# A change to a kernel

A Trainium2 kernel in Tile for eight cores. Each change is traced through the code before it is run; then its result is given, and at the end why.

## The inputs

From the reference program:

~~~python
kernel_name = 'mk_xattn_ffn_d1_seqx_r8_2c07eb'
~~~

The reference program's inputs, by name, type and shape, before any split over the cores:

~~~text
x: bfloat16 [16, 56, 256]
ctx_512: bfloat16 [16, 1500, 64]
L0_xattn_Wq: bfloat16 [256, 256]
L0_xattn_Wkv_expand: bfloat16 [512, 64]
L0_xattn_Wout: bfloat16 [256, 256]
L0_ffn_w_gate: bfloat16 [1024, 256]
L0_ffn_w_up: bfloat16 [1024, 256]
L0_ffn_w_down: bfloat16 [256, 1024]
~~~

## The kernel

This version passes the check below.

~~~python
import numpy as np
import ml_dtypes
from concourse import mybir
import concourse.bass as bass
import concourse.tile as tile
BF = mybir.dt.bfloat16
F32 = mybir.dt.float32
F16 = mybir.dt.float16
ALU = mybir.AluOpType
ACTF = mybir.ActivationFunctionType
AX = mybir.AxisListType
EPS = 1e-5
NEG = -1.0e30
R16 = 1536.0
RBF = 192.0
C_ID = 0
C_MASK = C_ID + 128
C_HB = C_MASK + 56
C_VB = C_HB + 2
C_EP = C_VB + 2
C_N = 256
def _consts():
    bf = ml_dtypes.bfloat16
    c = np.zeros((128, C_N), np.float32)
    c[:, C_ID:C_ID + 128] = np.eye(128)
    for b in range(2):
        for q in range(56):
            c[64 * b + q, C_MASK + q + 1:C_MASK + 56] = NEG
    p = np.arange(128)
    for h in range(2):
        c[:, C_HB + h] = (p % 32) // 16 == h
    for hh in range(2):
        c[:, C_VB + hh] = p // 64 == hh
    rest = 16.0 * np.sqrt(EPS)
    for r in range(3):
        part = float(np.float32(rest).astype(bf))
        c[r, C_EP] = part
        rest -= part
    return c.astype(bf)
def input_shard_spec():
    c = ("core_a", "core_b", "hbm")
    return {"x": (c, None, None), "ctx_512": (c, None, None),
            "L0_ffn_w_gate": (c, None), "L0_ffn_w_up": (c, None), "L0_ffn_w_down": (None, c)}
def kernel(tc, ins, outs):
    nc = tc.nc
    table = nc.inline_tensor(_consts())
    E = mybir.EngineType
    with (
        tc.sbuf_pool(name="sb", bufs=1) as sb,
        tc.tile_pool(name="psum", bufs=1, space=bass.MemoryType.PSUM) as psum,
        tc.manual_schedule(engines={E.PE, E.DVE, E.Activation, E.Pool}),
    ):
        _Kernel(tc, nc, ins, outs[0], table, sb, psum).run()
class _Kernel:
    def __init__(self, tc, nc, ins, out, table, sb, psum):
        self.tc, self.nc, self.ins, self.out, self.table = tc, nc, ins, out, table
        self.sb, self.psum = sb, psum
        self.n = 0
    def S(self, shape, dt, name=None):
        self.n += 1
        return self.sb.tile(shape, dt, name=name or f"t{self.n}")
    def P(self, bank, dt=F32):
        self.n += 1
        return self.psum.tile([128, 512 if dt == F32 else 1024], dt, name=f"p{bank}_{self.n}", tag=f"bank{bank}")
    def run(self):
        tc, nc, ins, S, P = self.tc, self.nc, self.ins, self.S, self.P
        x, ctx = ins["x"], ins["ctx_512"]
        wq_d, wkv_d, wo_d = ins["L0_xattn_Wq"], ins["L0_xattn_Wkv_expand"], ins["L0_xattn_Wout"]
        wg_d, wu_d, wd_d = ins["L0_ffn_w_gate"], ins["L0_ffn_w_up"], ins["L0_ffn_w_down"]
        cst = S([128, C_N], BF, "cst")
        xp = S([112, 256], BF, "xp")
        cx = S([56, 2, 64], BF, "cx")
        wq = S([128, 2, 256], BF, "wq")
        wkv = S([128, 4, 64], BF, "wkv")
        wo = S([128, 2, 256], BF, "wo")
        wsh = [S([128, 256], BF, f"wsh{i}") for i in range(3)]
        nc.sync.dma_start(out=xp[:], in_=x.rearrange("b s f -> (b s) f"))
        nc.scalar.dma_start(out=cst[:], in_=self.table[:, :])
        nc.sync.dma_start(out=wkv[:], in_=wkv_d.rearrange("(p a) i -> p a i", a=4))
        nc.sync.dma_start(out=wq[:], in_=wq_d.rearrange("(a p) i -> p a i", p=128))
        nc.gpsimd.dma_start(out=cx[:], in_=ctx[:, 0:56, :].rearrange("b k l -> k b l"))
        nc.gpsimd.dma_start(out=wsh[0][:], in_=wg_d[:, :])
        nc.gpsimd.dma_start(out=wsh[1][:], in_=wu_d[:, :])
        nc.gpsimd.dma_start(out=wsh[2][:].rearrange("p (a i) -> p a i", a=2), in_=wd_d.rearrange("(p a) i -> p a i", a=2))
        nc.gpsimd.dma_start(out=wo[:], in_=wo_d.rearrange("(a p) i -> p a i", p=128))
        self.loaded = (cst, xp, cx, wq, wkv, wo, wsh)
        every = [S([128, 8, 256], BF, f"every{c}") for c in range(4)]
        sums = S([128, 9, 3], F32, "sums")
        wall = [S([128, 8, 256], BF, f"wall{i}") for i in range(3)]
        self.shared = (*every, sums, *wall)
        with tc.collective(replica_groups=[list(range(8))], sems=8,
                           shared_outs=[*(t[:] for t in every + wall), sums[:, 0:8]]) as cl:
            self.body(cl)
    def body(self, cl):
        tc, nc, S, P = self.tc, self.nc, self.S, self.P
        cst, xp, cx, wq, wkv, wo, wsh = self.loaded
        every, (sums, *wall) = self.shared[0:4], self.shared[4:]
        ident = cst[:, C_ID:C_ID + 128]
        i112 = ident[0:112, 0:112]
        wz = S([128, 512], BF, "wz")
        nc.vector.memset(wz[:], 0.0)
        ctxT = S([128, 2, 2, 64], BF, "ctxT")
        nc.vector.memset(ctxT[:], 0.0)
        ones = S([128, 128], BF, "ones")
        nc.vector.memset(ones[:], 1.0)
        shf = S([112, 128], F32, "shf")
        nc.vector.memset(shf[:], 0.0)
        onesf = S([128, 128], F32, "onesf")
        nc.vector.memset(onesf[:], 1.0 / 262144.0)
        nc.vector.memset(sums[:, 8, :], EPS * 2048.0)
        neg = S([128, 128], BF, "neg")
        nc.vector.memset(neg[:], -R16)
        wkT = S([128, 2, 128], BF, "wkT")
        nc.vector.memset(wkT[64:128], 0.0)
        ct = S([128, 2, 258], BF, "ct")
        nc.vector.memset(ct[:], -1.0 / 256.0)
        nc.vector.memset(ct[:, :, 256:257], 0.0)
        nc.vector.memset(ct[:, :, 257:258], 1.0 / 256.0)
        xrT = S([128, 2, 2, 64], BF, "xrT")
        nc.vector.memset(xrT[:], 0.0)
        vb = S([128, 2, 8, 34], BF, "vb")
        e = S([128, 16, 64], BF, "e")
        nc.vector.memset(e[:, :, 56:64], 0.0)
        wvT = S([128, 4, 64], BF, "wvT")
        nc.vector.memset(wvT[64:128], 0.0)
        half = S([128, 1], F32, "half")
        nc.gpsimd.memset(half[:], -0.5)
        mone = S([128, 3], F32, "mone")
        nc.gpsimd.memset(mone[:], -1.0)
        bneg = S([128, 1], F32, "bneg")
        nc.gpsimd.memset(bneg[:], -RBF)
        bpos = S([128, 1], F32, "bpos")
        nc.gpsimd.memset(bpos[:], R16)
        for b in range(2):
            nc.gpsimd.tensor_copy(out=shf[:, 64 * b:64 * b + 56], in_=cst[0:112, C_ID + 56 * b:C_ID + 56 * b + 56])
        sc = [P(g) for g in range(4)]
        def busy(t, count, n=512):
            for _ in range(count):
                nc.tensor.matmul(t[:, 0:n], lhsT=wz[:, 0:128], rhs=wz[:, 0:n], start=True, stop=True, skip_group_check=True)
        for g in (0, 1, 2, 3, 3):
            busy(sc[g], 1)
        busy(sc[3], 1, 128)
        st = S([112, 6], F32)
        nc.vector.bn_stats(out=st[:], in_=xp[:])
        mv = S([112, 2], F32)
        nc.vector.bn_aggr(out=mv[:], in_=st[:])
        xc = S([112, 256], BF, "xc")
        nc.vector.tensor_scalar(out=xc[:], in0=xp[:], scalar1=mv[:, 0:1], scalar2=None, op0=ALU.subtract)
        vr = S([112, 1], F32)
        nc.gpsimd.tensor_scalar(out=vr[:], in0=mv[:, 1:2], scalar1=16.0, scalar2=16.0 * EPS, op0=ALU.mult, op1=ALU.add)
        rs0 = S([112, 1], F32)
        nc.gpsimd.tensor_tensor(out=rs0[:], in0=vr[:], in1=half[0:112, :], op=ALU.pow)
        for k in range(2):
            nc.gpsimd.tensor_scalar(out=ct[:, k, k * 128:(k + 1) * 128], in0=ident, scalar1=1.0, scalar2=-1.0 / 256.0,
                                    op0=ALU.mult, op1=ALU.add)
        idf = S([128, 128], F16, "idf")
        nc.gpsimd.tensor_copy(out=idf[:], in_=ident)
        asum = S([128, 3], F32, "asum")
        junk = S([128, 256], BF, "junk")
        xT = S([128, 2, 112], BF, "xT")
        wqT = S([128, 2, 2, 128], BF, "wqT")
        kTm = S([128, 2, 2, 112], BF, "kTm")
        qT = S([128, 2, 112], BF, "qT")
        rs1 = S([128, 1], F32, "rs1")
        woT = S([128, 2, 258], BF, "woT")
        nmax = S([128, 4, 4], BF, "nmax")
        ws = S([128, 3], F32, "ws")
        wi = S([128, 3], F32, "wi")
        eT = S([128, 4, 2, 128], BF, "eT")
        wr = [S([128, 256], BF, f"wr{i}") for i in range(3)]
        wt = [S([128, 256], BF, f"wt{i}") for i in range(3)]
        oN = [S([128, 8, 16], BF, f"oN{gg}") for gg in range(2)]
        oT = [S([128, 128], BF, f"oT{gg}") for gg in range(2)]
        rS = [S([128, 4, 2], F32, f"rS{gg}") for gg in range(2)]
        mask_b = cst[:, None, C_MASK:C_MASK + 56].to_broadcast([128, 4, 56])
        t_ = {}
        def s3(g):
            return sc[g][:, 0:224].rearrange("p (h k) -> p h k", h=4)
        def abs_sum(i):
            if i == 2:
                nc.vector.tensor_reduce(out=asum[:, i:i + 1], in_=wsh[i][:], axis=AX.X, op=ALU.add, apply_absolute_value=True)
                return
            nc.scalar.activation(out=junk[:], in_=wsh[i][:], func=ACTF.Abs, accum_out=asum[:, i:i + 1])
        def send_sums():
            inc = cl.remote_dma_broadcast_einops(sums[:, 0:8], asum[:], remote_sem=cl.sems[0], repeat="R p f -> S p R f")
            cl.wait_inc(cl.sems[0], inc, acquire=[sums[:, 0:8]])
        def cx_T():
            t_["cx"] = p = P(4, BF)
            for b in range(2):
                nc.tensor.transpose(p[0:64, b * 64:b * 64 + 56], cx[:, b, :], ident[0:56, 0:56])
        def cx_copy():
            nc.scalar.copy(out=ctxT[0:64, :, :, 0:56],
                           in_=t_["cx"][0:64, 0:128].rearrange("p (b k) -> p b k", b=2)[:, :, None, 0:56].to_broadcast([64, 2, 2, 56]))
        def kv_T(v):
            t_["kv", v] = p = P(6 + v, BF)
            for a in range(4):
                nc.tensor.transpose(p[0:64, a * 64:(a + 1) * 64], wkv[64 * v:64 * v + 64, a, :], ident[64 * v:64 * v + 64, 64 * v:64 * v + 64])
        def wk_copy(o):
            nc.vector.tensor_copy(out=wkT[0:64, o].rearrange("l (g p a) -> l a g p", g=4, a=4),
                                  in_=t_["kv", 0][0:64, 0:256].rearrange("l (a g o p) -> l o a g p", a=4, g=4, o=2)[:, o])
        def wv_copy():
            nc.vector.tensor_copy(out=wvT[0:64], in_=t_["kv", 1][0:64, 0:256].rearrange("l (a p) -> l a p", a=4))
        def x_T():
            t_["x"] = p = P(5, BF)
            for k in range(2):
                nc.tensor.transpose(p[:, k * 112:(k + 1) * 112], xc[:, k * 128:(k + 1) * 128], i112)
        def x_copy():
            nc.scalar.copy(out=xT[:], in_=t_["x"][:, 0:224].rearrange("p (a b) -> p a b", a=2))
        def wq_T(k):
            t_["wq", k] = p = P((7, 4)[k], BF)
            for a in range(2):
                nc.tensor.transpose(p[:, a * 128:(a + 1) * 128], wq[:, a, k * 128:(k + 1) * 128], ident)
        def wq_copy(k):
            (nc.vector.tensor_copy, nc.scalar.copy)[k](out=wqT[:, k].rearrange("l o (g r) -> l o g r", g=4),
                                  in_=t_["wq", k][:, 0:256].rearrange("l (g o r) -> l o g r", g=4, o=2))
        def k_mm():
            t_["k"] = p = P(6)
            for o in range(2):
                nc.tensor.matmul(p[:, o * 112:(o + 1) * 112].rearrange("p (b k) -> p b k", b=2),
                                 lhsT=wkT[:, o], rhs=ctxT[:, :, 0, 0:56], start=True, stop=True)
        def k_mask(o):
            nc.vector.tensor_tensor(out=kTm[:, o], in0=t_["k"][:, None, o * 112:(o + 1) * 112].to_broadcast([128, 2, 112]),
                                    in1=cst[:, C_HB:C_HB + 2, None].to_broadcast([128, 2, 112]), op=ALU.mult)
        def mask_mm(g):
            nc.tensor.matmul(s3(g), lhsT=ident, rhs=mask_b, start=True, stop=False, skip_group_check=True)
        def mask_copy(g, copy):
            copy(out=s3(g), in_=mask_b)
        def q_mm(k):
            if k == 0:
                t_["q"] = P(5)
            for o in range(2):
                nc.tensor.matmul(t_["q"][:, o * 112:(o + 1) * 112], lhsT=wqT[:, k, o], rhs=xT[:, k, :],
                                 start=(k == 0 and o == 0), stop=(k == 1), skip_group_check=True)
        def q_copy():
            nc.scalar.copy(out=qT[:], in_=t_["q"][:, 0:224].rearrange("p (a b) -> p a b", a=2))
        def rs_mm():
            t_["rs"] = p = P(5)
            nc.tensor.matmul(p[:, 0:1], lhsT=shf[:], rhs=rs0[:], start=True, stop=True)
        def rs_copy():
            nc.scalar.copy(out=rs1[:], in_=t_["rs"][:, 0:1])
        def qk():
            for g in range(4):
                for o in range(2):
                    for b in range(2):
                        nc.tensor.matmul(s3(g)[64 * b:64 * b + 56, 2 * o:2 * o + 2, :],
                                         lhsT=qT[32 * g:32 * g + 32, o, 56 * b:56 * b + 56],
                                         rhs=kTm[32 * g:32 * g + 32, o, :, 56 * b:56 * b + 56],
                                         start=False, stop=False, skip_group_check=True, tile_position=(32 * g, 64 * b))
        def row_max(g):
            nc.vector.tensor_reduce(out=nmax[:, g, :], in_=s3(g), axis=AX.X, op=ALU.max, negate=True)
        def max_mm(g):
            nc.tensor.matmul(s3(g), lhsT=ident, rhs=nmax[:, g, :, None].to_broadcast([128, 4, 56]),
                             start=False, stop=True, skip_group_check=True)
        def exp(g):
            nc.scalar.activation(out=e[:, 4 * g:4 * g + 4, 0:56], in_=s3(g), func=ACTF.Exp, scale=rs1[:])
        def v_mm(b):
            if b == 0:
                t_["v"] = P(7)
            nc.tensor.matmul(t_["v"][:, b * 256:(b + 1) * 256].rearrange("m (p a) -> m p a", a=4),
                             lhsT=ctxT[:, b].rearrange("p a b -> p (a b)"),
                             rhs=wvT[:].rearrange("l a p -> l p a"), start=True, stop=True)
        def v_copy(t, copy):
            copy(
                out=vb[64 * t:64 * t + 64, :, :, 16 * t:16 * t + 16].rearrange("p b h d -> p (b h) d"),
                in_=t_["v"][64 * t:64 * t + 64, :].rearrange("p (g t d) -> p g t d", t=2, d=16)[:, :, t, :])
        def xr_T():
            t_["xr"] = p = P(4, BF)
            for a in range(2):
                nc.tensor.transpose(p[:, a * 112:(a + 1) * 112], xp[:, a * 128:(a + 1) * 128], i112)
        def xr_copy():
            nc.scalar.copy(out=xrT[:, :, :, 0:56].rearrange("p a b k -> p (a b) k"),
                           in_=t_["xr"][:, 0:224].rearrange("p (a b) -> p a b", a=4))
        def wo_mm(k):
            t_["wo", k] = p = P((6, 4)[k])
            for a in range(2):
                nc.tensor.matmul(p[:, 0:258], lhsT=wo[:, a, k * 128:(k + 1) * 128],
                                 rhs=ct[:, a, :], start=(a == 0), stop=(a == 1))
        def wo_copy(k):
            nc.scalar.copy(out=woT[:, k, :], in_=t_["wo", k][:, 0:258])
        def res_init(d):
            t_["px", d] = px = P((7, 5)[d])
            for k in range(2):
                nc.tensor.matmul(px[:, 0:258], lhsT=xrT[:, k].rearrange("p a b -> p (a b)"), rhs=ct[:, k, :],
                                 start=(k == 0), stop=False, skip_group_check=True)
            nc.tensor.matmul(px[:, 256:257], lhsT=ones[:], rhs=cst[:, C_EP:C_EP + 1], start=False, stop=False, skip_group_check=True)
        def res_add(gg, d):
            nc.tensor.matmul(t_["px", d][:, 0:258], lhsT=oT[gg][:], rhs=woT[:, gg, :], start=False, stop=(gg == 1),
                             skip_group_check=True)
        def w_mean_mm():
            t_["sw"] = p = P(5)
            nc.tensor.matmul(p[:, 0:27], lhsT=onesf[:], rhs=sums[:].rearrange("p r f -> p (r f)"), start=True, stop=True)
        def w_scale():
            nc.vector.tensor_reduce(out=ws[:], in_=t_["sw"][:, 0:27].rearrange("p (r f) -> p f r", f=3), axis=AX.X, op=ALU.add)
        def w_inv():
            nc.gpsimd.tensor_tensor(out=wi[:], in0=ws[:], in1=mone[:], op=ALU.pow)
        def w_round(i, eng):
            eng.tensor_scalar(out=wr[i][:], in0=wsh[i][:], scalar1=wi[:, i:i + 1], scalar2=RBF, op0=ALU.mult, op1=ALU.add)
        def w_T(i):
            if i != 1:
                t_["w", i] = P(i, BF)
            p = t_["w", i - i % 2]
            for k in range(2):
                nc.tensor.transpose(p[:, (i % 2) * 256 + k * 128:(i % 2) * 256 + (k + 1) * 128], wr[i][:, k * 128:(k + 1) * 128], ident)
        def w_sign(i):
            if i == 2:
                o = wt[i][:].rearrange("l (p a) -> l a p", a=2)
                p = t_["w", 2][:, 0:256].rearrange("l (a p) -> l a p", a=2)
            else:
                o = wt[i][:].rearrange("l (a p) -> l a p", p=64)
                p = t_["w", 0][:, 0:512].rearrange("l (a c p) -> l a c p", c=2, p=64)[:, :, i, :]
            nc.scalar.activation(out=o, in_=p, func=ACTF.Sign, bias=bneg[:])
        def w_send(i):
            inc = cl.remote_dma_broadcast_einops(wall[i][:], wt[i][:], remote_sem=cl.sems[1 + i], repeat="R p f -> S p R f")
            cl.wait_inc(cl.sems[1 + i], inc, acquire=[wall[i][:]])
        def e_T(g, bank):
            t_["e", g] = p = P(bank, BF)
            for o in range(2):
                nc.tensor.transpose(p[:, o * 128:(o + 1) * 128],
                                    e[:, 4 * g + 2 * o:4 * g + 2 * o + 2, :].rearrange("p a b -> p (a b)"), ident)
        def e_copy(g):
            nc.vector.tensor_copy(out=eT[:, g], in_=t_["e", g][:, 0:256].rearrange("p (a b) -> p a b", a=2))
        def e_T2():
            t_["e", 0] = p = P(0, BF)
            for g in range(2):
                for o in range(2):
                    nc.tensor.transpose(p[:, (2 * g + o) * 128:(2 * g + o + 1) * 128],
                                        e[:, 4 * g + 2 * o:4 * g + 2 * o + 2, :].rearrange("p a b -> p (a b)"), ident)
        def e_copy2():
            nc.vector.tensor_copy(out=eT[:, 0:2].rearrange("p a b c -> p (a b) c"),
                                  in_=t_["e", 0][:, 0:512].rearrange("p (a b) -> p a b", a=4))
        def av(gg):
            p = P((3, 6)[gg])
            t_["av", gg] = po3 = p[:, 0:136].rearrange("p (h t) -> p h t", h=4)
            for j in range(2):
                for o in range(2):
                    g = 2 * gg + j
                    for b in range(2):
                        nc.tensor.matmul(po3[64 * b:64 * b + 64, j * 2 + o, :], lhsT=eT[:, g, o, 64 * b:64 * b + 64],
                                         rhs=vb[:, b, 2 * g + o, :], start=True, stop=True, skip_group_check=True)
        def av_inv(gg):
            nc.vector.reciprocal(out=rS[gg][:], in_=t_["av", gg][:, :, 32:34])
        def av_norm(gg):
            nc.vector.tensor_tensor(out=oN[gg][:].rearrange("p (h t) d -> p h t d", h=4),
                                    in0=t_["av", gg][:, :, 0:32].rearrange("p h (t d) -> p h t d", t=2),
                                    in1=rS[gg][:, :, :, None].to_broadcast([128, 4, 2, 16]), op=ALU.mult)
        def o_T(gg):
            t_["o", gg] = p = P((4, 1)[gg], BF)
            nc.tensor.transpose(p[:, 0:128], oN[gg][:].rearrange("p h d -> p (h d)"), ident)
        def o_copy(gg):
            nc.vector.tensor_copy(out=oT[gg][:], in_=t_["o", gg][:, 0:128])
        sq = S([128, 257], BF, "sq")
        v2 = S([128, 1], F32)
        sde = S([128, 1], F32)
        def square():
            nc.scalar.activation(out=sq[:], in_=t_["px", 1][:, 0:257], func=ACTF.Square, scale=1.0 / 16.0, accum_out=v2[:])
            nc.scalar.activation(out=sde[:], in_=v2[:], func=ACTF.Sqrt, scale=EPS * EPS)
        def pads():
            nc.gpsimd.memset(vb[:], 0.0)
            nc.gpsimd.tensor_copy(out=vb[:, :, :, 32:34].rearrange("p b h t -> p (b h) t"),
                                  in_=cst[:, None, C_VB:C_VB + 2].to_broadcast([128, 16, 2]))
        vcopy = nc.vector.tensor_copy
        nc.scalar.preload_act_table(ACTF.Exp)
        mask_copy(0, nc.scalar.copy), mask_copy(1, nc.scalar.copy), mask_copy(2, vcopy)
        cx_T(), cx_copy(), kv_T(0), x_T()
        wk_copy(0), wk_copy(1), x_copy()
        wq_T(0), wq_copy(0), wq_T(1), wq_copy(1)
        k_mm()
        k_mask(0), k_mask(1)
        abs_sum(0)
        q_mm(0), q_mm(1), q_copy()
        mask_mm(3), kv_T(1)
        abs_sum(1), abs_sum(2), send_sums(), pads()
        wv_copy()
        qk()
        rs_mm(), rs_copy(), xr_T(), xr_copy()
        wo_mm(0)
        row_max(0), max_mm(0)
        row_max(1)
        v_mm(0), v_mm(1), max_mm(1)
        w_mean_mm()
        row_max(2), max_mm(2)
        wo_mm(1)
        row_max(3), max_mm(3)
        w_scale(), w_inv(), v_copy(0, vcopy), v_copy(1, vcopy)
        for g in range(4):
            exp(g)
        wo_copy(0), wo_copy(1)
        nc.scalar.preload_act_table(ACTF.Sqrt)
        e_T2(), e_copy2()
        res_init(1)
        e_T(2, 1), e_copy(2)
        e_T(3, 2), e_copy(3)
        for i in range(3):
            w_round(i, nc.gpsimd)
        av(0), av_inv(0), av_norm(0)
        av(1), av_inv(1)
        res_init(0)
        w_T(0)
        o_T(0), av_norm(1), o_copy(0)
        w_T(1), w_sign(0), w_send(0), w_sign(1), w_send(1)
        o_T(1), o_copy(1)
        res_add(0, 1), res_add(0, 0)
        res_add(1, 1), res_add(1, 0)
        w_T(2)
        square()
        nc.scalar.preload_act_table(ACTF.Silu)
        w_sign(2), w_send(2)
        pxd, pxa = t_["px", 0], t_["px", 1]
        pxq = [P(6), P(4)]
        for k in range(2):
            nc.tensor.matmul(pxq[k][:, 0:128], lhsT=ones[0:1, :], rhs=neg[0:1, :], start=True, stop=False, skip_group_check=True)
        busy(P(3), 2)
        mx = S([128, 1], F32)
        nc.vector.tensor_reduce(out=mx[:], in_=pxd[:, 0:256], axis=AX.X, op=ALU.max, apply_absolute_value=True)
        dd = S([128, 1], F32)
        nc.vector.tensor_scalar(out=dd[:], in0=mx[:], scalar1=1.0 / 127.0, scalar2=sde[:], op0=ALU.mult, op1=ALU.add)
        rc = S([128, 1], F32)
        nc.vector.reciprocal(out=rc[:], in_=dd[:])
        ist = S([128, 1], F32)
        nc.vector.reciprocal(out=ist[:], in_=sde[:])
        xqT = S([128, 2, 128], BF, "xqT")
        xq = [S([128, 128], F16, f"xq{k}") for k in range(2)]
        nc.vector.tensor_scalar(out=xq[0][:], in0=pxd[:, 0:128], scalar1=rc[:], scalar2=R16, op0=ALU.mult, op1=ALU.add)
        nc.vector.tensor_scalar(out=xq[1][:], in0=pxd[:, 128:256], scalar1=rc[:], scalar2=R16, op0=ALU.mult, op1=ALU.add)
        sx = S([128, 1], F32)
        nc.vector.tensor_scalar(out=sx[:], in0=ist[:], scalar1=EPS, scalar2=dd[:], op0=ALU.mult, op1=ALU.mult)
        for k in range(2):
            nc.tensor.matmul(pxq[k][:, 0:128], lhsT=xq[k][:], rhs=idf[:], start=False, stop=True, skip_group_check=True)
            nc.vector.tensor_scalar(out=xqT[:, k, :], in0=pxq[k][:, 0:128], scalar1=-128.0, scalar2=127.0,
                                    op0=ALU.max, op1=ALU.min)
        sgu = S([128, 2], F32)
        nc.vector.tensor_scalar(out=sgu[:], in0=ws[:, 0:2], scalar1=sx[:], scalar2=None, op0=ALU.mult)
        esu = S([128, 1], F32)
        nc.vector.reciprocal(out=esu[:], in_=sgu[:, 1:2])
        nc.vector.tensor_scalar(out=esu[:], in0=esu[:], scalar1=EPS, scalar2=None, op0=ALU.mult)
        sud = S([128, 1], F32)
        nc.vector.tensor_tensor(out=sud[:], in0=sgu[:, 1:2], in1=ws[:, 2:3], op=ALU.mult)
        h = S([128, 8, 2, 64], BF, "h")
        sl = S([128, 8, 2, 64], F32, "sl")
        mm = S([128, 4], F32)
        pieces = ((0, 0, 4), (0, 4, 8), (1, 0, 4), (1, 4, 8))
        def h_max(n):
            c, r0, r1 = pieces[n]
            nc.vector.tensor_reduce(out=mm[:, n:n + 1], in_=h[:, r0:r1, c, :], axis=AX.XY, op=ALU.max, apply_absolute_value=True)
        for n, (c, r0, r1) in enumerate(pieces):
            cols = (r1 - r0) * 64
            G, U = [P(bank)[:, 0:cols].rearrange("p (a b) -> p a b", b=64) for bank in ((3, 1), (0, 2), (6, 7), (3, 1))[n]]
            for i, k in ((0, 0), (1, 0), (0, 1), (1, 1)) if n == 0 else ((0, 0), (0, 1), (1, 0), (1, 1)):
                nc.tensor.matmul((G, U)[i], lhsT=xqT[:, k, :],
                                 rhs=wall[c][:].rearrange("p r (i k b) -> p i k r b", i=2, k=2)[:, i, k, r0:r1],
                                 start=(k == 0), stop=(k == 1), skip_group_check=True)
            nc.scalar.activation(out=sl[:, r0:r1, c, :], in_=G, func=ACTF.Silu, scale=sgu[:, 0:1])
            nc.vector.tensor_tensor(out=h[:, r0:r1, c, :], in0=sl[:, r0:r1, c, :], in1=U, op=ALU.mult)
            if n:
                h_max(n - 1)
        h_max(3)
        m1 = S([128, 1], F32)
        nc.scalar.copy(out=m1[:], in_=pxa[:, 257:258])
        x1 = S([128, 256], F32, "x1")
        nc.scalar.activation(out=x1[:], in_=pxa[:, 0:256], func=ACTF.Identity, bias=m1[:])
        py = [P(4), P(5)]
        for c in range(2):
            for k in range(8):
                nc.tensor.matmul(py[c][:, 0:128], lhsT=neg[:], rhs=wall[2][:, k, c * 128:(c + 1) * 128],
                                 start=(k == 0), stop=False, skip_group_check=True)
        busy(P(3), 2)
        ma = S([128, 1], F32)
        nc.vector.tensor_reduce(out=ma[:], in_=mm[:], axis=AX.X, op=ALU.max)
        dh = S([128, 1], F32)
        nc.vector.tensor_scalar(out=dh[:], in0=ma[:], scalar1=1.0 / 127.0, scalar2=esu[:], op0=ALU.mult, op1=ALU.add)
        rh = S([128, 1], F32)
        nc.vector.reciprocal(out=rh[:], in_=dh[:])
        hq = S([128, 1024], F16, "hq")
        hf = h[:].rearrange("p r c b -> p (r c b)")
        nc.scalar.activation(out=hq[:, 768:1024], in_=hf[:, 768:1024], func=ACTF.Identity, scale=rh[:], bias=bpos[:])
        hqT = S([128, 8, 128], F16, "hqT")
        phs = []
        for c in range(4):
            if c < 3:
                nc.vector.tensor_scalar(out=hq[:, c * 256:(c + 1) * 256], in0=hf[:, c * 256:(c + 1) * 256],
                                        scalar1=rh[:], scalar2=R16, op0=ALU.mult, op1=ALU.add)
            ph = P((6, 7, 0, 2)[c], F16)
            phs.append(ph)
            for j in range(2):
                nc.tensor.transpose(ph[:, j * 128:(j + 1) * 128], hq[:, (2 * c + j) * 128:(2 * c + j + 1) * 128], idf[:])
        for c in range(4):
            nc.vector.tensor_scalar(out=hqT[:, c * 2:c * 2 + 2, :], in0=phs[c][:, 0:256].rearrange("p (a b) -> p a b", a=2),
                                    scalar1=R16 - 128.0, scalar2=R16 + 127.0, op0=ALU.max, op1=ALU.min)
            for d in range(2):
                for k in range(c * 2, c * 2 + 2):
                    nc.tensor.matmul(py[d][:, 0:128], lhsT=hqT[:, k, :], rhs=wall[2][:, k, d * 128:(d + 1) * 128],
                                     start=False, stop=(k == 7), skip_group_check=True)
        fs = S([128, 1], F32)
        nc.vector.tensor_tensor(out=fs[:], in0=dh[:], in1=sud[:], op=ALU.mult)
        mine = S([128, 256], BF, "mine")
        for c in range(2):
            cols = slice(c * 128, (c + 1) * 128)
            nc.vector.scalar_tensor_tensor(out=mine[:, cols], in0=py[c][:, 0:128], scalar=fs[:], in1=x1[:, cols], op0=ALU.mult, op1=ALU.add)
        out_dmas = []
        ov = self.out.rearrange("(r b) s f -> b s r f", b=2)
        for i in range(4):
            b, s0 = i // 2, 28 * (i % 2)
            p0 = 64 * b + s0
            rows = every[i][p0:p0 + 28]
            inc = cl.remote_dma_broadcast_einops(rows, mine[p0:p0 + 28, :], remote_sem=cl.sems[4 + i], repeat="R p f -> S p R f")
            cl.wait_inc(cl.sems[4 + i], inc, acquire=[rows])
            out_dmas.append((nc.sync if i % 2 == 0 else nc.scalar, ov[b][s0:s0 + 28], rows))
        for eng, o, rows in out_dmas:
            eng.dma_start(out=o, in_=rows)
~~~

## The check

Each version is built for the chip and then run in the instruction-level simulator with its race detector on. The run must end, and the outputs must be finite and agree with the reference within bounds. A version can fail by a data race, a semaphore race, a deadlock, NaN or inf, wrong values, a read of memory that it has not written, or a refusal by the build. The simulator fills memory that was never written with NaN and refuses most reads of bytes that still belong to an earlier tile. Tile gives a tile its slot at its first write; tiles of one tag take their slots in the order in which the code first writes them, while other ready work may be reordered; a deadlock over slots is found when the kernel is built.

## Change 1, to the kernel above

~~~diff
--- before.py
+++ after.py
@@ -3,6 +3,7 @@
 from concourse import mybir
 import concourse.bass as bass
 import concourse.tile as tile
+from concourse.libnrt import CoreAddress, get_dma_mask_from_physical, logical_to_physical_core_id
 BF = mybir.dt.bfloat16
 F32 = mybir.dt.float32
 F16 = mybir.dt.float16
@@ -496,14 +497,24 @@
         for c in range(2):
             cols = slice(c * 128, (c + 1) * 128)
             nc.vector.scalar_tensor_tensor(out=mine[:, cols], in0=py[c][:, 0:128], scalar=fs[:], in1=x1[:, cols], op0=ALU.mult, op1=ALU.add)
-        out_dmas = []
+        P0 = ((0, 28), (28, 36), (64, 28), (92, 36))
+        for arm in tc.SwitchCoreId([mybir.EngineType.Pool], n=256):
+            rank = arm.logical % 8
+            phys = logical_to_physical_core_id(arm.logical - rank, arm.node_id_4)
+            dst = CoreAddress.from_physical(phys)
+            mask = get_dma_mask_from_physical(arm.pa.phys, phys)
+            for i in range(4):
+                p0 = P0[i][0]
+                cl.remote_dma(every[i][p0:p0 + 28, rank, :], mine[p0:p0 + 28, :], remote_sem=cl.sems[4 + i],
+                              pid=dst.pnc, routing_id=dst.rid, dma_engine_mask=mask)
+            if rank == 0:
+                total = sum(bin(get_dma_mask_from_physical(logical_to_physical_core_id(arm.logical + r, arm.node_id_4), phys)).count("1")
+                            for r in range(8))
+                for i in range(4):
+                    p0 = P0[i][0]
+                    cl.wait_inc(cl.sems[4 + i], total, acquire=[every[i][p0:p0 + 28]])
         ov = self.out.rearrange("(r b) s f -> b s r f", b=2)
         for i in range(4):
             b, s0 = i // 2, 28 * (i % 2)
-            p0 = 64 * b + s0
-            rows = every[i][p0:p0 + 28]
-            inc = cl.remote_dma_broadcast_einops(rows, mine[p0:p0 + 28, :], remote_sem=cl.sems[4 + i], repeat="R p f -> S p R f")
-            cl.wait_inc(cl.sems[4 + i], inc, acquire=[rows])
-            out_dmas.append((nc.sync if i % 2 == 0 else nc.scalar, ov[b][s0:s0 + 28], rows))
-        for eng, o, rows in out_dmas:
-            eng.dma_start(out=o, in_=rows)
+            p0 = P0[i][0]
+            (nc.sync if i % 2 == 0 else nc.scalar).dma_start(out=ov[b][s0:s0 + 28], in_=every[i][p0:p0 + 28])
~~~

### Trace

1. The diff, hunk by hunk.
 - Imports: `CoreAddress`, `get_dma_mask_from_physical` and `logical_to_physical_core_id` are added. No buffer is touched.
 - `out_dmas` is removed and `P0` is added, with pairs (0,28), (28,36), (64,28), (92,36).
 - A `tc.SwitchCoreId([Pool], n=256)` loop is added. Each arm issues four `cl.remote_dma` from `mine[p0:p0+28, :]` to `every[i][p0:p0+28, rank, :]`, with semaphores `cl.sems[4..7]`.
 - Inside `if rank == 0:` there are four `cl.wait_inc(..., total, acquire=[...])`.
 - The four broadcasts and the four unconditional waits are removed.
 - The output DMAs stay on sync and scalar, outside the switch, and now take their rows from `every[i][p0:p0 + 28]` directly.

2. Indices. The old `p0 = 64 * b + s0` with `b, s0 = i // 2, 28 * (i % 2)` gives 0, 28, 64, 92. `P0[i][0]` gives the same four numbers. The second entries 28 and 36 are never used; only 28 rows are sent or read. Rows 0..27, 28..55, 64..91 and 92..119 all fit in 128 partitions. Closed by `P0[i][0]`.

3. Shapes. `every[i]` is `[128, 8, 256]` BF, so `every[i][p0:p0+28, rank, :]` is `[28, 256]`. `mine` is `[128, 256]` BF and `mine[p0:p0+28, :]` is `[28, 256]`. There is no cast and both sides are SBUF. A DMA may start at partition 28 or 92, as the passing `mine[p0:p0 + 28, :]` slices did. Slot `rank` runs 0..7 within the dimension of 8. No out-of-bounds access.

4. Which core does each send target?
 - `rank = arm.logical % 8`, and `phys = logical_to_physical_core_id(arm.logical - rank, ...)`.
 - Logical 0: rank 0, target core 0.
 - Logical 3: rank 3, target core 0.
 - Logical 7: rank 7, target core 0.
 - In the eight-core group every arm that runs targets core 0, through `pid=dst.pnc, routing_id=dst.rid`.
 - So core 0 receives `every[i][.., 0, :]` to `every[i][.., 7, :]`, eight disjoint slices for each `i`.
 - Nothing in the loop sends to cores 1 to 7.

5. Is the wait on core 0 sized right? Each sender uses `mask = get_dma_mask_from_physical(arm.pa.phys, phys)`. `total` sums the popcounts of the same function over `r` in 0..7, with the sender `arm.logical + r` and the same `phys`. The Trainium skill's DMA page says that each participating engine's last descriptor posts a strongly ordered +1, which lands after that engine's data. If a remote DMA posts one per mask bit, the count equals all the data of all eight senders. The builder's handling of `dma_engine_mask` is not printed, so this stays an assumption. Each `i` has its own semaphore and one wait, so two pieces do not mix. No partial sum of the senders reaches `total`, so no alternative set of increments meets it.

6. Can a core other than 0 hang? Semaphores 4..7 receive no increments on cores 1..7, and no wait is executed there, because `cl.wait_inc` stands under `if rank == 0:`. Core 0 sends to itself as well, so slot 0 is filled and counted. Semaphores 0..3 are untouched. No cycle is seen.

7. Is the source ready before the send? `mine` is written by the two `scalar_tensor_tensor` on VectorE, for columns 0..127 and 128..255. The Pool arm reads `mine[p0:p0+28, :]` after both in program order, and Tile tracks that read. Rows 56..63 and 120..127 are not sent. Closed by the ordering of `mine`.

8. The output DMAs on core 0. `every[i][p0:p0 + 28]` is acquired by `wait_inc` in the arm before the switch ends, and the DMA follows the switch in the code. All 8 rank slots of 28 rows by 256 are landed when the wait passes. `ov[b][s0:s0 + 28]` has the shape `[28, 8, 256]`, which matches. On core 0 the output should be right.

9. The output DMAs on cores 1..7. The line `(nc.sync if i % 2 == 0 else nc.scalar).dma_start(out=ov[b][s0:s0 + 28], in_=every[i][p0:p0 + 28])` is outside the switch and outside `if rank == 0:`. It therefore runs on every core. Who writes `every[i]` on core 3?
 - The allocation `every = [S([128, 8, 256], BF, f"every{c}") for c in range(4)]` writes nothing.
 - The memsets in `body` cover `wz`, `ctxT`, `ones`, `shf`, `onesf`, `sums[:, 8]`, `neg`, `wkT`, `ct`, `xrT`, `e` and `wvT` on VectorE, and `half`, `mone`, `bneg`, `bpos` and `vb` on Pool. None touches `every`.
 - Before the change the only writer was the broadcast from all eight cores.
 - After the change core 3's own `remote_dma` names `every[i]` as destination but lands on core 0.
 So on cores 1..7 all four tiles hold no written byte.

10. What do those cores do? Core 3, i = 0: sync reads partitions 0..27 of `every0`, 8 × 256 bf16 each, all NaN fill, and writes them to `out` rows of b = 0, s = 0..27. For i = 3, scalar reads partitions 92..119 and writes b = 1, s = 28..55. All of core 3's `out` is therefore NaN. The tiles have distinct names, hence distinct tags in a `bufs=1` pool, so the bytes are not an earlier tile's.

11. Does this matter to the check? `self.out` is each core's own `outs[0]`. `input_shard_spec` lists only inputs, and the passing kernel makes every core produce the full output. How the check gathers `out` from eight cores is not printed. If it looks at core 0 alone and ignores NaN elsewhere, the version would pass. The stated rule is that outputs must be finite, and seven of the eight outputs are not.

12. Remaining places. The switch is placed on Pool only, and `remote_dma` and the helper names come from unseen library code, so a refusal there cannot be shown. Dropping `out_dmas` leaves the DMA for i = 0 in the code before that for i = 1, with no shared bytes. No PSUM bank is touched, and SBUF does not grow.

13. Weighing. Core 0's path closes on `total` and `acquire`. The certain fault is step 9: cores 1..7 copy a never-written `every[i]` to `out`, on every schedule. It could be reported as a read of unwritten memory. Since memory is NaN-filled and a DMA merely moves the bytes, the expected sign is NaN reaching the output. The forecast is a failure by NaN, with the unseen gathering of `out` as the remaining chance of a pass.

Verdict before the run: it produces NaN or inf (chance of passing: 27 in 100).

### Result

The version read memory that it had not written, or went out of bounds.

~~~text
concourse.bass_interp.WorkerFailure: Worker process crashed during simulation: 2 (exit code 1), 3 (exit code 1), 4 (exit code 1), 5 (exit code 1), 6 (exit code 1), 7 (exit code 1), 8 (exit code 1)
Worker 2 raised RuntimeError: Attempt to read data for sbuf tensor every0_121 (id: 15) accessed memory that's uninitialized
(The other workers' errors are in this exception's `raised`, and on stderr.)
~~~

## Trying a fix

Step 9 found this fault: workers 2 to 8 would be cores 1 to 7, and `every0_121` is their `every[0]`, read by the output DMA for i = 0. The repair must confine those reads to rank 0; its Pool arm already selects that core.

~~~diff
--- before.py
+++ after.py
@@ -499,4 +499,5 @@
             nc.vector.scalar_tensor_tensor(out=mine[:, cols], in0=py[c][:, 0:128], scalar=fs[:], in1=x1[:, cols], op0=ALU.mult, op1=ALU.add)
         P0 = ((0, 28), (28, 36), (64, 28), (92, 36))
+        ov = self.out.rearrange("(r b) s f -> b s r f", b=2)
         for arm in tc.SwitchCoreId([mybir.EngineType.Pool], n=256):
             rank = arm.logical % 8
@@ -514,7 +515,4 @@
                     p0 = P0[i][0]
                     cl.wait_inc(cl.sems[4 + i], total, acquire=[every[i][p0:p0 + 28]])
-        ov = self.out.rearrange("(r b) s f -> b s r f", b=2)
-        for i in range(4):
-            b, s0 = i // 2, 28 * (i % 2)
-            p0 = P0[i][0]
-            (nc.sync if i % 2 == 0 else nc.scalar).dma_start(out=ov[b][s0:s0 + 28], in_=every[i][p0:p0 + 28])
+                    b, s0 = i // 2, 28 * (i % 2)
+                    nc.gpsimd.dma_start(out=ov[b][s0:s0 + 28], in_=every[i][p0:p0 + 28])
~~~

Only rank 0 now reads `every`, after its arm's count, and the copies use Pool, the one engine of the switch. The new risk is that the check may also compare `out` on cores 1 to 7, which nothing writes now. The mask popcounts in `total` and DMAs inside an arm are also unproved. These leave a little better than an even chance. Chance of passing: 60 in 100.

The patched version passed the check.

The pass bears out that the unguarded reads were the fault, and that the check accepts cores 1 to 7 with no printed write to `out`; the patched version was not run on a chip. The patch cures the fault and keeps the gather to core 0. It gives up the sync and scalar queues, since Pool now issues all four output DMAs. Filling `every` on all cores by the broadcasts, as before, would also mend it, but would take back the gather.

## Why change 1 failed

The deciding rule comes from the check's statement: a version can fail by a read of memory that it has not written, as by the output DMAs' reads of `every` here. A `cl.wait_inc` supplies no bytes, so it could not make those reads sound. Before the change the eight cores' `remote_dma_broadcast_einops` calls together filled the rows of `every` that are read, on all eight cores.

On a chip the failing version would copy whatever bytes SBUF held to seven outputs; whether anything uses those outputs is not shown (not run).

The trace in hindsight. The cause was right, but the predicted symptom was wrong. Step 9 decided it.
Step 10, "All of core 3's `out` is therefore NaN", is false: the read of `every0` was refused first. Step 11's "seven of the eight outputs are not" and step 13's "the expected sign is NaN reaching the output" fail likewise.
Step 11, "If it looks at core 0 alone and ignores NaN elsewhere, the version would pass", is false: the workers crashed before any comparison.
Step 8, "acquired by `wait_inc` in the arm before the switch ends", is false: `wait_inc` holds nothing there; the later reads wait after the join.
Step 6, "Semaphores 4..7 receive no increments on cores 1..7, and no wait is executed there", is false: a read after the join waits on every core for the largest count over the arms, and the join pads the arms that announced less up to it. Its conclusion that those cores do not hang stands, but the padding brings no data.
Step 5's count and step 12's legality rested on unseen library code; the patched version's pass supports both in the simulator.

To carry over. When a broadcast to all cores becomes a gather to one core, check that every later read of the destination buffer runs only on a core where the bytes it reads have been written, by the gather or otherwise; in this check a refused read of unwritten bytes comes before any NaN that it could carry to an output.
